# A change to a kernel

A Trainium2 kernel in raw Bass. Each change is traced through the code before it is run; then its result is given, and at the end why.

## The reference

~~~python
import numpy as np
import jax
import jax.numpy as jnp
def _softmax(x, axis=-1):
    return jax.nn.softmax(x, axis=axis)
def _gelu(x):
    return jax.nn.gelu(x, approximate=True)
def _silu(x):
    return jax.nn.silu(x)
def _sigmoid(x):
    return jax.nn.sigmoid(x)
def _layernorm(x, axis=-1, eps=1e-05):
    m = jnp.mean(x, axis=axis, keepdims=True)
    v = jnp.var(x, axis=axis, keepdims=True)
    return (x - m) / jnp.sqrt(v + eps)
def _scatter_add(tgt, idx, src, axis=0):
    return tgt.at[idx].add(src)
def _segment_sum(src, seg, n):
    return jax.ops.segment_sum(src, seg, n)
kernel_name = 'mk_flamingo_gated_d1_seqx_r4_421739'
def setup_inputs(seed: int=0):
    np.random.seed(seed)
    _w = jnp.asarray
    def _rec_inputs():
        import jax
        import jax.numpy as jnp
        _rk = jax.random.key(seed)
        x = -0.0002928 + 1 * jax.random.normal(jax.random.fold_in(_rk, 1), (2, 1024, 256), jnp.float32)
        _lenS = 1024 - jax.random.randint(jax.random.fold_in(_rk, 7), (2,), 0, max(1, 1024 // 4) + 1, jnp.int32)
        _lenS2 = 77 - jax.random.randint(jax.random.fold_in(_rk, 8), (2,), 0, max(1, 77 // 4) + 1, jnp.int32)
        _ctx_1024P = jax.random.normal(jax.random.fold_in(_rk, 11), (2, 16, 256), jnp.float32)
        _ctx_1024c = jax.random.dirichlet(jax.random.fold_in(_rk, 511), 0.3 * jnp.ones((16,), jnp.float32), (2, 77))
        _ctx_1024t = jnp.einsum('bsk,bkd->bsd', _ctx_1024c, _ctx_1024P)
        _ctx_1024t = _ctx_1024t * jax.lax.rsqrt(jnp.mean(jnp.square(_ctx_1024t)) + 1e-12) * 0.953939
        ctx_1024 = -1.39393e-06 + 0.999914 * (_ctx_1024t + 0.3 * jax.random.normal(jax.random.fold_in(_rk, 611), (2, 77, 256), jnp.float32))
        fside_BxS2_0 = jax.random.uniform(jax.random.fold_in(_rk, 12), (2, 77), jnp.float32, 0.0, 0.999833)
        _g = jax.random.normal(jax.random.fold_in(_rk, 9001), (2, 1), jnp.float32)
        _g = jnp.sign(_g) * jnp.maximum(jnp.abs(_g), 1.0) + (_g == 0) * 1.0
        g_xattn = _g[0]
        g_ffn = _g[1]
        return (x, ctx_1024, fside_BxS2_0, g_xattn, g_ffn)
    x, ctx_1024, fside_BxS2_0, g_xattn, g_ffn = _rec_inputs()
    def _L0_xattn_setup():
        import jax, jax.numpy as jnp
        import numpy as np
        B, NQ, S, D = (2, 512, 512, 256)
        H, HD, OUT = (16, 64, 256)
        key = jax.random.key(seed)
        ks = jax.random.split(key, 8)
        scale = 1.0 / np.sqrt(D)
        return {'queries': jax.random.normal(ks[0], (B, NQ, D), jnp.float32), 'keys': jax.random.normal(ks[1], (B, S, D), jnp.float32), 'values': jax.random.normal(ks[2], (B, S, D), jnp.float32), 'indicators': jax.random.uniform(ks[3], (B, S), jnp.float32), 'Wq': jax.random.normal(ks[4], (D, H * HD), jnp.float32) * scale, 'Wk': jax.random.normal(ks[5], (D, H * HD), jnp.float32) * scale, 'Wv': jax.random.normal(ks[6], (D, H * HD), jnp.float32) * scale, 'Wo': jax.random.normal(ks[7], (H * HD, OUT), jnp.float32) * scale}
    _L0_xattn_all = _L0_xattn_setup()
    _L0_xattn_in = {k: v for k, v in _L0_xattn_all.items() if k in ('Wq', 'Wk', 'Wv', 'Wo')}
    del _L0_xattn_all
    def _L0_ffn_setup():
        import jax, jax.numpy as jnp
        import numpy as np
        B, S, H, F, E = (4, 512, 256, 1024, 8)
        key = jax.random.key(seed)
        ks = jax.random.split(key, 8)
        s = 1.0 / np.sqrt(H)
        sf = 1.0 / np.sqrt(F)
        return {'x': jax.random.normal(ks[0], (B, S, H), jnp.float32), 'wr': jax.random.uniform(ks[1], (H, E), jnp.float32, -s, s), 'br': jax.random.uniform(ks[2], (E,), jnp.float32, -s, s), 'w1': jax.random.uniform(ks[3], (E, H, F), jnp.float32, -s, s), 'b1': jax.random.uniform(ks[4], (E, F), jnp.float32, -s, s), 'w2': jax.random.uniform(ks[5], (E, F, H), jnp.float32, -sf, sf), 'b2': jax.random.uniform(ks[6], (E, H), jnp.float32, -sf, sf)}
    _L0_ffn_all = _L0_ffn_setup()
    _L0_ffn_in = {k: v for k, v in _L0_ffn_all.items() if k in ('wr', 'br', 'w1', 'b1', 'w2', 'b2')}
    del _L0_ffn_all
    return {'x': x, 'ctx_1024': ctx_1024, 'fside_BxS2_0': fside_BxS2_0, 'g_xattn': g_xattn, 'g_ffn': g_ffn, 'L0_xattn_Wq': _L0_xattn_in['Wq'], 'L0_xattn_Wk': _L0_xattn_in['Wk'], 'L0_xattn_Wv': _L0_xattn_in['Wv'], 'L0_xattn_Wo': _L0_xattn_in['Wo'], 'L0_ffn_wr': _L0_ffn_in['wr'], 'L0_ffn_br': _L0_ffn_in['br'], 'L0_ffn_w1': _L0_ffn_in['w1'], 'L0_ffn_b1': _L0_ffn_in['b1'], 'L0_ffn_w2': _L0_ffn_in['w2'], 'L0_ffn_b2': _L0_ffn_in['b2']}
def reference(x, ctx_1024, fside_BxS2_0, g_xattn, g_ffn, L0_xattn_Wq, L0_xattn_Wk, L0_xattn_Wv, L0_xattn_Wo, L0_ffn_wr, L0_ffn_br, L0_ffn_w1, L0_ffn_b1, L0_ffn_w2, L0_ffn_b2):
    import jax
    import jax.numpy as jnp
    def _L0_xattn_ref(queries, keys, values, indicators, Wq, Wk, Wv, Wo):
        import jax, jax.numpy as jnp
        import numpy as np
        B, NQ, S, D = (2, 512, 512, 256)
        H, HD, OUT = (16, 64, 256)
        b, nq, _ = queries.shape
        s = keys.shape[1]
        Q = (queries @ Wq).reshape(b, nq, H, HD).transpose(0, 2, 1, 3)
        K = (keys @ Wk).reshape(b, s, H, HD).transpose(0, 2, 1, 3)
        V = (values @ Wv).reshape(b, s, H, HD).transpose(0, 2, 1, 3)
        scores = jnp.einsum('bhqd,bhkd->bhqk', Q, K) / jnp.sqrt(jnp.float32(HD))
        probs = jax.nn.softmax(scores, axis=-1)
        probs = probs * indicators[:, None, None, :]
        ctx = jnp.einsum('bhqk,bhkd->bhqd', probs, V)
        ctx = ctx.transpose(0, 2, 1, 3).reshape(b, nq, H * HD)
        return ctx @ Wo
    def _L0_ffn_ref(x, wr, br, w1, b1, w2, b2):
        import jax, jax.numpy as jnp
        import numpy as np
        B, S, H, F, E = (4, 512, 256, 1024, 8)
        scores = jnp.einsum('bsh,he->bse', x, wr) + br
        expert_id = jnp.argmax(scores, axis=-1)
        h = jnp.einsum('bsh,ehf->ebsf', x, w1) + b1[:, None, None, :]
        h = jax.nn.gelu(h, approximate=False)
        y = jnp.einsum('ebsf,efh->ebsh', h, w2) + b2[:, None, None, :]
        one_hot = jax.nn.one_hot(expert_id, E, dtype=x.dtype)
        out = jnp.einsum('ebsh,bse->bsh', y, one_hot)
        return out
    x = x + jnp.tanh(g_xattn[0]) * _L0_xattn_ref(_layernorm(x, axis=-1), ctx_1024, ctx_1024, fside_BxS2_0, L0_xattn_Wq, L0_xattn_Wk, L0_xattn_Wv, L0_xattn_Wo)
    x = x + jnp.tanh(g_ffn[0]) * _L0_ffn_ref(_layernorm(x, axis=-1), L0_ffn_wr, L0_ffn_br, L0_ffn_w1, L0_ffn_b1, L0_ffn_w2, L0_ffn_b2)
    return x
_drawn_inputs = setup_inputs
def setup_inputs(seed=0):
    import zlib
    import numpy as np
    out = dict(_drawn_inputs(seed))
    spreads = {}
    factors = {'L0_ffn_b1': 5.142, 'L0_ffn_b2': 3.649}
    for name, (base, spread) in spreads.items():
        noise = np.random.default_rng([zlib.crc32(name.encode()), seed]).standard_normal(out[name].shape)
        drawn = base * np.exp(spread * noise) if base else spread * noise
        out[name] = jnp.asarray(drawn.astype(out[name].dtype))
    for name, factor in factors.items():
        out[name] = (out[name] * factor).astype(out[name].dtype)
    return out
~~~

## The kernel

This version passes the check below. Parts that the changes do not touch are left out, as marked.

~~~python
import concourse.bass as bass
from concourse import mybir
from contextlib import ExitStack
F32 = mybir.dt.float32
F16 = mybir.dt.float16
BF16 = mybir.dt.bfloat16
I32 = mybir.dt.int32
U32 = mybir.dt.uint32
ALU = mybir.AluOpType
ACT = mybir.ActivationFunctionType
X_AXIS = mybir.AxisListType.X
P = 128
EPS = 1e-5
def gated_cross_attention_then_routed_ffn(nc, x, ctx_in, ind, g_attn, g_ffn, wq, wk, wv, wo,
                                          wr, br, w1, b1, w2, b2, out):
    B, NQ, D = x.shape
    KEYS = ctx_in.shape[1]
    HD = 64
    H = wq.shape[1] // HD
    NE, _, F = w1.shape
    DK = D // P
    FC = F // P
    PAIRS = H // 2
    HK = H * KEYS
    KC = -(-HK // P)
    HKP = KC * P
    T = B * NQ // P
    assert B == 2 and D == 256 and T == 16 and F == 1024 and NE == 8
    HPB = 512 // KEYS
    BANKS = [(h0, min(HPB, H - h0)) for h0 in range(0, H, HPB)]
    NB = len(BANKS)
    PPB = HPB // 2
    SC_A = 64.0
    SC_P = 1024.0
    SC_VW = 16.0
    SC_W1 = 64.0
    SC_W2 = 256.0
    NTOK = B * NQ
    CAP = NTOK + P
    NT = (NTOK + NE * (P - 1)) // P
    ROWS = 4
    RW = D + 4
    PAD_ID = 4095.0
    rowbuf = nc.dram_tensor("rowbuf", (NE * CAP + P, RW), F32, kind="Internal").ap()
    PK = 2 * KEYS
    spans = [[(a, c * P - a * PK) for a in range(PAIRS) if -P < c * P - a * PK < PK] for c in range(KC)]
    OFF = -min(o for chunk in spans for _, o in chunk)
    WID = OFF + P + max(o for chunk in spans for _, o in chunk)
    outf = out.rearrange("b n d -> (b n) d")
    FLAG = 5
    ctx = ExitStack()
    with ctx:
        def sb(name, shape, dt):
            return ctx.enter_context(nc.sbuf_tensor(name, shape, dt))
        def sem(name):
            return ctx.enter_context(nc.semaphore(name))
        WE = 2 * F
        WALL = sb("WALL", [P, NE, 4, WE], F16)
        wflat = WALL[:, :, :, :].rearrange("p e q n -> p (e q n)")
        EXP = 4 * WE
        def early(expert, n, off=0):
            a = expert * EXP + 2 * off
            return wflat[:, a:a + 2 * n].bitcast(F32)
        NBD = PAIRS * B * 2 * KEYS
# ... lines 65 to 81 left out
        stage = sb("stage", [P, 2, WE], F32)
# ... lines 83 to 140 left out
        GROUP = 4
        DIGITS = GROUP + 2
        QP = -(-(NT + FLAG) // GROUP)
        assert NE ** DIGITS < 2 ** 24
        epad = sb("epad", [P, GROUP * QP + DIGITS], F32)
        qacc = sb("qacc", [P, 2, QP], F32)
        qtab = sb("qtab", [P, QP], I32)
        sc1 = ctx.enter_context(nc.sbuf_tensor("padrow", [P, RW], F32))
        inner = ExitStack()
        def sbi(name, shape, dt):
            return inner.enter_context(nc.sbuf_tensor(name, shape, dt))
        xth = sbi("xth", [P, DK, T * P], F16)
        xtl = sbi("xtl", [P, DK, T * P], F16)
        vwh = sbi("vwh", [P, B, KC, D], F16)
        vwl = sbi("vwl", [P, B, KC, D], F16)
        pth = sbi("pth", [P, 2, KC, P], F16)
        ptl = sbi("ptl", [P, 2, KC, P], F16)
        xr = sbi("xr", [P, 2, D], F32)
        xn2 = sbi("xn2", [P, D], F32)
        xt2 = sbi("xt2", [P, DK, P], F32)
        inner.close()
        inner = ExitStack()
        b2t = sbi("b2t", [P, NE, D], F32)
        ra = sbi("ra", [P, 2, RW], F32)
        rb = sbi("rb", [P, 2, RW], F32)
        xnf = sbi("xnf", [P, 2, D], F32)
        fxh = sbi("fxh", [P, 2, DK, P], F16)
        fxl = sbi("fxl", [P, 2, DK, P], F16)
        hid = sbi("hid", [P, 2, FC, P], F32)
        hh = sbi("hh", [P, 2, FC, P], F16)
        hl = sbi("hl", [P, 2, FC, P], F16)
        yt = sbi("yt", [P, D], F32)
        yo = sbi("yo", [P, 2, D], F32)
        inner.close()
        ps = [ctx.enter_context(nc.psum_tensor(f"ps{i}", [P, 512], F32)) for i in range(8)]
        S = ps[0:NB]
        PT = ps[3:6]
        O = ps[6]
        R = ps[7]
        RT, RS, RP = R[:, 0:D], R[:, D:D + NE], O[:, D:D + NE]
        CPB = 4
        PTB = [(c0, min(CPB, KC - c0)) for c0 in range(0, KC, CPB)]
        ld_ctx, ld_wk, ld_wv, ld_wq, ld_wo = (sem(n) for n in ("ld_ctx", "ld_wk", "ld_wv", "ld_wq", "ld_wo"))
        ld_x = [sem("ld_x0"), sem("ld_x1")]
        ld_small = sem("ld_small")
        ld_b1 = sem("ld_b1")
        consts = sem("consts")
        passed = sem("passed")
        const_id = sem("const_id")
        bd_zero = sem("bd_zero")
        filled = sem("filled")
        act_out = sem("act_out")
        dve_out = sem("dve_out")
        gate_ok = sem("gate_ok")
        vsc_ok = sem("vsc_ok")
        ln1_st = sem("ln1_st")
        ln1_mv = sem("ln1_mv")
        ln1_ve = sem("ln1_ve")
        ln1_rs = sem("ln1_rs")
# ... lines 200 to 234 left out
        s_rk = sem("s_rk")
        s_po = sem("s_po")
        s_ct = sem("s_ct")
        row_free = [sem(f"row_free{r}") for r in range(ROWS)]
        ld_xr = [sem("ld_xr0"), sem("ld_xr1")]
        w_in = [sem("w_in0"), sem("w_in1")]
        w_hi = sem("w_hi")
        w_lo = sem("w_lo")
        pad0 = sem("pad0")
        padded = sem("padded")
        pool_padded = sem("pool_padded")
        ld_b2 = sem("ld_b2")
        tab = sem("tab")
        tabs_ok = sem("tabs_ok")
        n_ok = sem("n_ok")
        ld_ra = [sem("ld_ra0"), sem("ld_ra1")]
        ld_rb = [sem("ld_rb0"), sem("ld_rb1")]
        f_xn = sem("f_xn")
        f_xt = sem("f_xt")
        f_xh = sem("f_xh")
        f_xl = sem("f_xl")
        f_h = sem("f_h")
        f_ge = sem("f_ge")
        f_hh = sem("f_hh")
        f_hl = sem("f_hl")
        f_y = sem("f_y")
        f_t1 = sem("f_t1")
        f_yo = sem("f_yo")
        f_id = sem("f_id")
        f_sc = [sem("f_sc0"), sem("f_sc1")]
        block = ctx.enter_context(nc.Block())
        NCONSTS = 13
        def wait(eng, s, v):
            if not isinstance(v, int) or v > 0:
                eng.wait_ge(s, v)
        def wait_apart(eng, s, v):
            wait(eng, s, v)
            eng.sem_inc(passed, 1)
        LAG = 4
        PEEL = 8
        def steps(eng, body):
            for s in range(PEEL):
                body(s, s % ROWS)
            with eng.Fori(PEEL // ROWS, T // ROWS) as q:
                for r in range(ROWS):
                    body(ROWS * q + r, r)
            for s in range(T, T + LAG):
                body(s, s % ROWS)
        VWF = KC // 2
        VW_STEPS = {0: range(0, 3), 1: range(3, VWF)}
        def vw_parts(s):
            return [(B - 1, i, i, ps[6 + i % 2]) for i in VW_STEPS.get(s, ())] if isinstance(s, int) else []
        def vw_at(i, b):
            return [v[:, b, 2 * i:2 * i + 2, :].rearrange("p c d -> p (c d)") for v in (vwh, vwl)]
        def has(s, lag):
            return not isinstance(s, int) or 0 <= s - lag < T
        FPEEL = 12
        def fsteps(eng, body):
            for s in range(FPEEL):
                body(s, s % GROUP)
            with eng.Fori(FPEEL // GROUP, NT // GROUP) as q:
                for r in range(GROUP):
                    body(GROUP * q + r, r)
            for s in range(NT - NT % GROUP, NT + FLAG):
                body(s, s % GROUP)
        PAD_SPLIT = (3, 6)
        FIRST = 4
        def fhas(s, lag):
            return not isinstance(s, int) or 0 <= s - lag < NT
        NP = 2 * NE
        AT_STEP = {1: 0, 2: 1, 3: 2, 16: 3, 17: 4, 18: 5, 19: 6}
        BETWEEN = range(len(AT_STEP), len(AT_STEP) + 0)
        AT_FSTEP = {p - BETWEEN.stop + 3: p for p in range(BETWEEN.stop, NP)}
        assert max(AT_FSTEP) < FPEEL
        def load_piece(p):
            if p >= 2:
                nc.sync.wait_ge(w_hi, p - 1)
                nc.sync.wait_ge(w_lo, p - 1)
            if p % 2 == 0:
                src, dst = w1[p // 2].rearrange("(k p) n -> p k n", p=P), stage[:, 0, :].rearrange(
                    "p (k n) -> p k n", k=DK)
            else:
                src, dst = w2[p // 2].rearrange("(c p) d -> p c d", p=P), stage[:, 1, :].rearrange(
                    "p (c d) -> p c d", c=FC)
            nc.sync.dma_start(dst, src).then_inc(w_in[p % 2], 16)
        def high_of_piece(p):
            nc.scalar.wait_ge(w_in[p % 2], 16 * (p // 2 + 1))
            nc.scalar.activation(WALL[:, p // 2, 2 * (p % 2), :], stage[:, p % 2, :], ACT.Copy,
                                 scale=(SC_W1, SC_W2)[p % 2]).then_inc(w_hi, 1)
        def low_of_piece(p):
            nc.vector.wait_ge(w_hi, p + 1)
            nc.vector.scalar_tensor_tensor(WALL[:, p // 2, 2 * (p % 2) + 1, :], stage[:, p % 2, :],
                                           (SC_W1, SC_W2)[p % 2], WALL[:, p // 2, 2 * (p % 2), :],
                                           ALU.mult, ALU.subtract).then_inc(w_lo, 1)
        fills = [("ctxT", 0, "D")]
        fills += [("k", g, "D") for g in range(NB)]
        fills += [("wqT", g, "AD"[g % 2]) for g in range(4)]
        fills += [("b1", 0, "D")]
        fills += [("a", (b, k, g), "D") for b in range(B) for k in range(DK) for g in range(NB)]
        fills += [("v", g, "D") for g in range(NB)]
        fills += [("x", g, "D") for g in range(T // 2)]
        fills += [("vw", (b, i), "D") for b in range(B - 1) for i in range(KC // 2)]
        released = []
        n_rel = {"A": 0, "D": 0}
        for kind, _, who in fills:
            n_rel[who] += 1
            released.append((who, n_rel[who]))
        hi_done = sem("hi_done")
        his = {}
        for n, (kind, _, _) in enumerate(fills):
            if kind in ("a", "x", "vw"):
                his[n] = len(his) + 1
        of_kind = {}
        for n, (kind, arg, _) in enumerate(fills):
            of_kind.setdefault(kind, []).append(n)
        LN1_AT = (of_kind["a"][5], of_kind["a"][11])
        def emptied(eng, n):
            who, v = released[n]
            eng.wait_ge(act_out if who == "A" else dve_out, v)
        def all_emptied(eng, kind):
            for who in "AD":
                v = max([released[n][1] for n in of_kind[kind] if released[n][0] == who], default=0)
                if v:
                    eng.wait_ge(act_out if who == "A" else dve_out, v)
        @block.sync
        def _(sp):
# ... lines 361 to 386 left out
            def load_rows(t, buf, sems):
                r = sp.value_load(rtab[0:1, bass.ds(t, 1)], min_val=0, max_val=NE * CAP)
                sp.dma_start(buf, rowbuf[bass.ds(r, P), :]).then_inc(sems, 16)
# ... lines 390 to 397 left out
            def fbody(s, quad):
                par = quad % 2
                if not isinstance(s, int) or FIRST <= s + 1 < NT:
                    wait(sp, f_xn, s)
                    load_rows(s + 1, ra[:, 1 - par, :], ld_ra[1 - par])
                if fhas(s, 4):
                    t = s - 4
                    wait(sp, f_yo, t - 1)
                    wait(sp, f_id, t - 1)
                    load_rows(t, rb[:, par, :], ld_rb[par])
                if isinstance(s, int) and s in AT_FSTEP and AT_FSTEP[s] + 2 < NP:
                    load_piece(AT_FSTEP[s] + 2)
            fsteps(sp, fbody)
        @block.gpsimd
        def _(pool):
# ... lines 413 to 450 left out
            def body(s, quad):
# ... lines 452 to 455 left out
                if has(s, 0):
                    pool.wait_ge(s_rz, s + 1)
                    pv = probs[:, par, 0:HK].rearrange("p (h k) -> p h k", h=H)
                    pool.tensor_tensor(pv, pv, rz[:, par, :].unsqueeze(2).to_broadcast([P, H, KEYS]),
                                       ALU.mult).then_inc(s_nm, 1)
                if has(s, 4):
                    wait_apart(pool, s_po, s - 4 + 1)
# ... lines 463 to 469 left out
            def fbody(s, quad):
                par = quad % 2
                if fhas(s, 2):
# ... lines 473 to 475 left out
                    pool.tensor_tensor(hl[:, par, :, :], hid[:, par, :, :], hh[:, par, :, :],
                                       ALU.subtract).then_inc(f_hl, 1)
                if fhas(s, 5):
                    pool.wait_ge(f_id, s - 5 + 1)
# ... lines 480 to 488 left out
        def _(act):
# ... lines 490 to 498 left out
            for n, (kind, arg, who) in enumerate(fills):
# ... lines 500 to 502 left out
                elif kind == "wqT" and who == "A":
                    act.wait_ge(filled, n + 1)
                    act.activation(wqT[:, 2 * arg:2 * arg + 2, :].rearrange("p a d -> p (a d)"),
                                   bank[:, :], ACT.Copy).then_inc(act_out, 1)
                elif kind == "a":
                    b, k, g = arg
                    h0, nh = BANKS[g]
                    act.wait_ge(filled, n + 1)
                    act.activation(ah[:, b, k, h0 * KEYS:(h0 + nh) * KEYS], bank[:, 0:nh * KEYS],
                                   ACT.Copy, scale=SC_A / HD ** 0.5).then_inc(hi_done, 1)
                elif kind == "x":
                    act.wait_ge(filled, n + 1)
                    act.activation(xth[:, :, 2 * arg * P:(2 * arg + 2) * P],
                                   bank[:, :].rearrange("p (k m) -> p k m", k=DK), ACT.Copy).then_inc(hi_done, 1)
                elif kind == "vw":
                    b, i = arg
                    act.wait_ge(filled, n + 1)
                    act.activation(vwh[:, b, 2 * i:2 * i + 2, :].rearrange("p c d -> p (c d)"), bank[:, :],
                                   ACT.Copy).then_inc(hi_done, 1)
                for half, at in enumerate(LN1_AT):
                    if n == at:
                        act.wait_ge(ln1_nr, half + 1)
                        for t in range(half * T // 2, (half + 1) * T // 2):
                            act.activation(xn[:, t, :], xall[:, t, :], ACT.Identity, bias=nmr1[:, t:t + 1],
                                           scale=rstd1[:, t:t + 1]).then_inc(ln1_xn, 1)
            def body(s, quad):
                par = quad % 2
                if has(s, 0):
                    wait(act, s_pt, NB * (s - 1))
                    wait(act, s_rz, s - 1)
                    for g, (h0, nh) in enumerate(BANKS):
# ... lines 534 to 540 left out
                        for b, i, n, bank in vw_parts(s)[g:(g + 1 if g < NB - 1 else VWF)]:
                            act.wait_ge(vw_full, n + 1)
                            act.activation(vw_at(i, b)[0], bank[:, :], ACT.Copy).then_inc(vw_hi, 1)
                if has(s, 2):
                    t = s - 2
# ... lines 546 to 549 left out
                    else:
                        src = x[bt, bass.ds((t - bt) * (P // 2), P), :]
                    act.dma_start(xr[:, par, :], src).then_inc(ld_xr[par], 16)
                if has(s, 1):
                    t = s - 1
                    wait(act, s_pv, t - 1)
                    for g, (c0, n) in enumerate(PTB):
                        act.wait_ge(s_pt, NB * t + g + 1)
                        act.activation(pth[:, 1 - par, c0:c0 + n, :].rearrange("p c m -> p (c m)"),
                                       PT[g][:, 0:n * P], ACT.Copy, scale=SC_P).then_inc(s_ph, 1)
                if isinstance(s, int) and s in AT_STEP and s < T:
                    high_of_piece(AT_STEP[s])
                if has(s, 3):
                    act.wait_ge(s_t2, s - 3 + 1)
                    wait(act, s_ro, s - 3)
                    act.activation(xt2[:, :, :].rearrange("p k m -> p (k m)"), RT, ACT.Copy).then_inc(s_tc, 1)
                if isinstance(s, int) and s in AT_STEP and s >= T:
                    if s == T:
# ... lines 568 to 578 left out
            def fbody(s, quad):
                par = quad % 2
                if fhas(s, 1):
# ... lines 582 to 584 left out
                    act.activation(fxh[:, 1 - par, :, :].rearrange("p k m -> p (k m)"), ps[1 - par][:, 0:D],
                                   ACT.Copy).then_inc(f_xh, 1)
                if fhas(s, 2):
                    t = s - 2
# ... lines 589 to 602 left out
        def _(pe):
            pe.wait_ge(consts, NCONSTS)
            for n, (kind, arg, who) in enumerate(fills):
# ... lines 606 to 615 left out
                elif kind in "kv":
                    if arg == 0:
                        emptied(pe, of_kind["ctxT"][0])
                        pe.wait_ge(ld_wk if kind == "k" else ld_wv, 16)
                    w = wk_s if kind == "k" else wv_s
                    pairs = range(arg * PPB, min((arg + 1) * PPB, PAIRS))
# ... lines 622 to 664 left out
            def router(s):
                if has(s, 4):
                    t = s - 4
                    pe.wait_ge(s_tc, t + 1)
                    for k in range(DK):
                        ins = pe.matmul(RS, xt2[:, k, :], wr_s[:, k, :], start=(k == 0), stop=(k == DK - 1))
                    ins.then_inc(s_ro, 1)
            def body(s, quad):
# ... lines 673 to 705 left out
                if has(s, 2):
                    t = s - 2
                    if isinstance(s, int) and s <= B + 1:
                        pe.wait_ge(vw_lo, VWF)
                    wait(pe, s_x2, t)
                    pb = par
                    for g, (c0, n) in enumerate(PTB):
                        pe.wait_ge(s_pl, NB * t + g + 1)
                        for c in range(c0, c0 + n):
                            for i, (l, r) in enumerate(((pth, vwh), (pth, vwl), (ptl, vwh))):
                                ins = pe.matmul(O[:, 0:D], l[:, pb, c, :], r[:, pb, c, :],
                                                start=(c == 0 and i == 0), stop=(c == KC - 1 and i == 2))
                    ins.then_inc(s_pv, 1)
                if has(s, 4):
# ... lines 720 to 733 left out
            packed = [None]
            def part_of(e, at, n):
                return wflat[:, at:at + (NE - 1) * EXP + n][:, bass.ds(e * EXP, n)]
            def fbody(s, quad):
                par = quad % 2
# ... lines 739 to 742 left out
                def e_of(digit):
                    return packed[0] // NE ** digit % NE
                if fhas(s, 1):
                    t = s - 1
                    pe.wait_ge(f_xn, t + 1)
                    wait(pe, f_xl, t - 1)
                    for k in range(DK):
                        ins = pe.transpose(ps[1 - par][:, k * P:(k + 1) * P], xnf[:, 1 - par, k * P:(k + 1) * P],
                                           ident[:, :])
                    ins.then_inc(f_xt, 1)
                if fhas(s, 4):
                    t = s - 4
                    e_out = e_of(quad)
                    if isinstance(s, int) and s < FPEEL:
                        pe.wait_ge(w_lo, 2 * e_out + 2)
                    pe.wait_ge(f_hl, t + 1)
                    wait(pe, f_yo, t - 1)
                if fhas(s, 2):
                    t = s - 2
                    e_in = e_of(2 + quad)
                    if isinstance(s, int) and s < FPEEL:
                        pe.wait_ge(w_lo, 2 * e_in + 1)
                    pe.wait_ge(f_xl, t + 1)
                    wait(pe, f_ge, 2 * (t - 1))
                for c in range(FC):
                    if fhas(s, 2):
                        hb = ps[2 + 2 * par + c // (FC // 2)]
                        dst = hb[:, (c % (FC // 2)) * P:(c % (FC // 2) + 1) * P]
                        for k in range(DK):
                            for i, (q, r) in enumerate(((0, fxh), (0, fxl), (1, fxh))):
                                ins = pe.matmul(dst, part_of(e_in, q * WE + k * F + c * P, P),
                                                r[:, par, k, :],
                                                start=(k == 0 and i == 0), stop=(k == DK - 1 and i == 2))
                        if c % (FC // 2) == FC // 2 - 1:
                            ins.then_inc(f_h, 1)
                    if fhas(s, 4):
                        for i, (l, q) in enumerate(((hh, 2), (hh, 3), (hl, 2))):
                            ins = pe.matmul(ps[6 + par][:, 0:D], l[:, par, c, :],
                                            part_of(e_out, q * WE + c * D, D),
                                            start=(c == 0 and i == 0), stop=(c == FC - 1 and i == 2))
                        if c == FC - 1:
                            ins.then_inc(f_y, 1)
                if isinstance(s, int) and s == FPEEL - 1:
                    pe.wait_ge(w_lo, NP)
            fsteps(pe, fbody)
        @block.vector
        def _(dve):
            dve.memset(bd_all, 0.0).then_inc(bd_zero, 1)
            dve.wait_ge(bd_zero, 1)
            def evacuate(n):
                kind, arg, who = fills[n]
                if who != "D":
                    return
                bank = ps[n % 8]
                dve.wait_ge(filled, n + 1)
                if kind == "ctxT":
                    ins = dve.tensor_copy(ctxT[:, :, :].rearrange("p k m -> p (k m)"), bank[:, 0:DK * B * KEYS])
                elif kind == "k":
                    a0, a1 = arg * PPB, min((arg + 1) * PPB, PAIRS)
                    for j in range(2):
                        rows = slice(j * HD, (j + 1) * HD)
                        ins = dve.tensor_copy(kbd[rows, a0:a1, :, j, :],
                                              bank[rows, 0:(a1 - a0) * B * KEYS].rearrange(
                                                  "p (a b k) -> p a b k", b=B, k=KEYS))
                elif kind == "v":
                    a0, a1 = arg * PPB, min((arg + 1) * PPB, PAIRS)
                    for j in range(2):
                        rows = slice(j * HD, (j + 1) * HD)
                        for b in range(B):
                            ins = dve.tensor_tensor(
                                vb[b][rows, a0:a1, OFF + j * KEYS:OFF + (j + 1) * KEYS],
                                bank[rows, 0:(a1 - a0) * B * KEYS].rearrange(
                                    "p (a b k) -> p a b k", b=B, k=KEYS)[:, :, b, :],
                                vsc[rows, b, :].unsqueeze(1).to_broadcast([HD, a1 - a0, KEYS]), ALU.mult)
                elif kind == "wqT":
                    ins = dve.tensor_copy(wqT[:, 2 * arg:2 * arg + 2, :].rearrange("p a d -> p (a d)"), bank[:, :])
                elif kind == "b1":
                    ins = dve.tensor_copy(b1c[:, :], bank[:, 0:NE * FC])
                elif kind == "a":
                    b, k, g = arg
# ... lines 823 to 825 left out
                    ins = dve.scalar_tensor_tensor(al[:, b, k, cols], bank[:, 0:nh * KEYS], SC_A / HD ** 0.5,
                                                   ah[:, b, k, cols], ALU.mult, ALU.subtract)
                elif kind == "x":
                    m = slice(2 * arg * P, (2 * arg + 2) * P)
                    dve.wait_ge(hi_done, his[n])
                    ins = dve.tensor_tensor(xtl[:, :, m], bank[:, :].rearrange("p (k m) -> p k m", k=DK),
                                            xth[:, :, m], ALU.subtract)
                elif kind == "vw":
                    b, i = arg
                    dve.wait_ge(hi_done, his[n])
                    ins = dve.tensor_tensor(vwl[:, b, 2 * i:2 * i + 2, :].rearrange("p c d -> p (c d)"), bank[:, :],
                                            vwh[:, b, 2 * i:2 * i + 2, :].rearrange("p c d -> p (c d)"),
                                            ALU.subtract)
                ins.then_inc(dve_out, 1)
            for n in range(of_kind["a"][0]):
# ... lines 841 to 843 left out
            def statistics(half):
                h = slice(half * T // 2, (half + 1) * T // 2)
                dve.wait_ge(ld_x[half], 32)
                for t in range(h.start, h.stop):
                    dve.bn_stats(bst1[:, t, :], xall[:, t, :]).then_inc(ln1_st, 1)
                for t in range(h.start, h.stop):
                    dve.wait_ge(ln1_st, t + 1)
                    dve.bn_aggr(mv[:, t, :], bst1[:, t, :]).then_inc(ln1_mv, 1)
                dve.wait_ge(ln1_mv, h.stop)
                dve.tensor_scalar(rstd1[:, h], mv[:, h, 1], EPS, None, ALU.add).then_inc(ln1_ve, 1)
            def shift(half):
                h = slice(half * T // 2, (half + 1) * T // 2)
                dve.wait_ge(ln1_rs, half + 1)
                dve.scalar_tensor_tensor(nmr1[:, h], mv[:, h, 0], -1.0, rstd1[:, h], ALU.mult, ALU.mult)\
                    .then_inc(ln1_nr, 1)
            statistics(0)
            dve.wait_ge(gate_ok, 1)
            dve.tensor_scalar(vsc[:, :, :].rearrange("p b k -> p (b k)"), ind_b[:, :], gates[:, 2:3], SC_VW,
                              ALU.mult, ALU.mult).then_inc(vsc_ok, 1)
            for i, n in enumerate(of_kind["a"]):
                if i == 2:
# ... lines 865 to 875 left out
            def body(s, quad):
                par = quad % 2
                t3, t4, other, r3 = s - 3, s - 4, 1 - par, (quad + 1) % ROWS
                def largest(g):
                    h0, nh = BANKS[g]
                    dve.wait_ge(s_sc, NB * s + g + 1)
                    dve.tensor_reduce(mx[:, h0:h0 + nh],
                                      S[g][:, 0:nh * KEYS].rearrange("p (h k) -> p h k", k=KEYS),
                                      X_AXIS, ALU.max).then_inc(s_mx, 1)
                def negated(g):
                    h0, nh = BANKS[g]
                    dve.wait_ge(s_mx, NB * s + g + 1)
                    dve.tensor_scalar(nb[:, h0:h0 + nh], mx[:, h0:h0 + nh], -1.0 / SC_A, None, ALU.mult)\
                        .then_inc(s_nb, 1)
# ... lines 890 to 896 left out
                if has(s, 3):
                    dve.wait_ge(s_pv, t3 + 1)
                    dve.wait_ge(ld_xr[other], (t3 - other) * 8 + 16)
                    wait(dve, row_free[r3], (t3 - r3) * (16 // ROWS))
                    dve.scalar_tensor_tensor(row[:, r3, 0:D], O[:, 0:D], 1.0 / (SC_P * SC_VW), xr[:, other, :],
                                             ALU.mult, ALU.add).then_inc(s_x2, 1)
                if has(s, 0):
                    largest(NB - 1)
                if has(s, 4):
                    dve.wait_ge(s_ro, t4 + 1)
                    dve.tensor_tensor(sc8[:, :], RS, br_b[:, :], ALU.add).then_inc(s_sb, 1)
                if has(s, 0):
                    negated(NB - 1)
# ... lines 910 to 915 left out
                if has(s, 3):
                    dve.tensor_scalar(row[:, r3, D + 2:D + 3], row[:, r3, D + 2:D + 3], float(ROWS // B * P), None,
                                      ALU.add).then_inc(ids_ok, 1)
                if has(s, 4):
                    dve.wait_ge(s_ix, t4 + 1)
# ... lines 921 to 931 left out
                if has(s, 3):
                    dve.wait_ge(s_ag, t3 + 1)
                    dve.tensor_scalar(ve2[:, :], mv2[:, 1:2], EPS, None, ALU.add).then_inc(s_ve, 1)
                if has(s, 3):
                    dve.wait_ge(s_rs, t3 + 1)
                    dve.scalar_tensor_tensor(row[:, r3, D + 1:D + 2], mv2[:, 0:1], -1.0, row[:, r3, D:D + 1],
                                             ALU.mult, ALU.mult).then_inc(s_nr, 1)
                    wait(dve, s_t2, t3)
                    dve.wait_ge(s_nr, t3 + 1)
                    dve.tensor_scalar(xn2[:, :], row[:, r3, 0:D], row[:, r3, D:D + 1], row[:, r3, D + 1:D + 2],
                                      ALU.mult, ALU.add).then_inc(s_xn, 1)
                if isinstance(s, int) and s - 1 in AT_STEP and s < T:
                    low_of_piece(AT_STEP[s - 1])
                for b, i, n, bank in vw_parts(s):
                    dve.wait_ge(vw_hi, n + 1)
                    hi, lo = vw_at(i, b)
                    dve.tensor_tensor(lo, bank[:, :], hi, ALU.subtract).then_inc(vw_lo, 1)
                if has(s, 0):
                    dve.wait_ge(s_ex, NB * (s + 1))
                    dve.reciprocal(rz[:, par, :], z[:, par, :]).then_inc(s_rz, 1)
                if has(s, 4):
                    dve.wait_ge(s_px, t4 + 1)
                    dve.tensor_tensor_reduce(junk8[:, :], onehot[:, :], RP, 1.0, 0.0, ALU.mult, ALU.add,
                                             rank[:, :]).then_inc(s_rk, 1)
                    dve.tensor_tensor(seen[:, :], seen[:, :], onehot[:, :], ALU.add).then_inc(s_ct, 1)
                    dve.wait_ge(s_rk, t4 + 1)
                    dve.scalar_tensor_tensor(pos[:, quad, :], idxf[:, :], float(CAP), rank[:, :],
                                             ALU.mult, ALU.add).then_inc(s_po, 1)
                if has(s, 1):
                    t = s - 1
                    for g, (c0, n) in enumerate(PTB):
                        dve.wait_ge(s_ph, NB * t + g + 1)
                        dve.scalar_tensor_tensor(ptl[:, other, c0:c0 + n, :].rearrange("p c m -> p (c m)"),
                                                 PT[g][:, 0:n * P], SC_P,
                                                 pth[:, other, c0:c0 + n, :].rearrange("p c m -> p (c m)"),
                                                 ALU.mult, ALU.subtract).then_inc(s_pl, 1)
                if isinstance(s, int) and s - 1 in AT_STEP and T < s < T + LAG - 1:
                    low_of_piece(AT_STEP[s - 1])
            steps(dve, body)
            tabn = [0]
            def link(ins):
                tabn[0] += 1
                ins.then_inc(tab, 1)
                dve.wait_ge(tab, tabn[0])
            dve.wait_ge(n_ok, 1)
            v = lambda t, a, b: t[:, 0:a * b].rearrange("p (a b) -> p a b", a=a)
            link(dve.tensor_tensor(v(tA, NE, T), RP.unsqueeze(2).to_broadcast([P, NE, T]), k128[:, :, :],
                                   ALU.is_gt))
            dve.tensor_tensor(ptab[:, :], RP, ecap[:, :], ALU.add)
            dve.scalar_tensor_tensor(ppos[:, :], RP, lane[:, 0:1], ecap[:, :], ALU.add, ALU.add)
            link(dve.tensor_reduce(nt_e[:, :], v(tA, NE, T), X_AXIS, ALU.add))
            link(dve.tensor_tensor(v(tA, NE, NE), nt_e[:, :].unsqueeze(1).to_broadcast([P, NE, NE]),
                                   incl[:, :, :], ALU.mult))
            link(dve.tensor_reduce(cum_e[:, :], v(tA, NE, NE), X_AXIS, ALU.add))
            link(dve.tensor_tensor(v(tA, NT, NE), cum_e[:, :].unsqueeze(1).to_broadcast([P, NT, NE]),
                                   jrow[:, :, :], ALU.is_le))
            dve.tensor_reduce(ej[:, :], v(tA, NT, NE), X_AXIS, ALU.add)
            link(dve.tensor_tensor(v(tB, NT, NE), v(tA, NT, NE),
                                   nt_e[:, :].unsqueeze(1).to_broadcast([P, NT, NE]), ALU.mult))
            link(dve.tensor_reduce(sj[:, :], v(tB, NT, NE), X_AXIS, ALU.add))
            dve.tensor_scalar(vj[:, :], ej[:, :], float(NE), float(P), ALU.is_lt, ALU.mult)
            dve.tensor_scalar(epad[:, 4:4 + NT], ej[:, :], float(NE - 1), None, ALU.min)
            link(dve.tensor_tensor(kj[:, :], jrow[:, :, 0], sj[:, :], ALU.subtract))
            link(dve.tensor_tensor(kj[:, :], kj[:, :], vj[:, :], ALU.mult))
            dve.tensor_scalar(etab[:, :], ej[:, :], float(NE - 1), None, ALU.min)
            digit = lambda d: epad[:, d:d + GROUP * QP].rearrange("p (q g) -> p q g", g=GROUP)[:, :, 0]
            acc = digit(DIGITS - 1)
            for d in range(DIGITS - 2, -1, -1):
                to = qacc[:, d % 2, :] if d else qtab[:, :]
                link(dve.scalar_tensor_tensor(to, acc, float(NE), digit(d), ALU.mult, ALU.add))
                acc = to
            link(dve.scalar_tensor_tensor(rtab[:, :], ej[:, :], float(CAP), kj[:, :], ALU.mult, ALU.add))
            dve.memset(junk8[:, 0:1], 0.0).then_inc(tabs_ok, 1)
            for p in (AT_STEP[T + LAG - 2], AT_STEP[T + LAG - 1], *BETWEEN):
                low_of_piece(p)
            def fbody(s, quad):
                par = quad % 2
                if fhas(s, 0):
                    wait(dve, f_xt, s - 1)
                    dve.wait_ge(ld_ra[par], (s - par) * 8 + 16)
                    dve.tensor_scalar(xnf[:, par, :], ra[:, par, 0:D], ra[:, par, D:D + 1], ra[:, par, D + 1:D + 2],
                                      ALU.mult, ALU.add).then_inc(f_xn, 1)
                if fhas(s, 5):
                    t, other = s - 5, 1 - par
                    e = dve.value_load(etab[0:1, bass.ds(t, 1)], min_val=0, max_val=NE - 1)
                    dve.wait_ge(f_y, t + 1)
                    if isinstance(s, int) and t == 0:
                        dve.wait_ge(ld_b2, 16)
                    wait(dve, f_yo, t)
                    dve.scalar_tensor_tensor(yt[:, :], ps[6 + other][:, 0:D], 1.0 / SC_W2,
                                             b2t[:, :, :].rearrange("p e d -> p (e d)")[:, bass.ds(e * D, D)],
                                             ALU.mult, ALU.add).then_inc(f_t1, 1)
                    dve.wait_ge(ld_rb[other], (t - other) * 8 + 16)
                    wait(dve, f_sc[other], (t - other) * 8)
                    dve.tensor_copy(ids[:, other, :], rb[:, other, D + 2:D + 3]).then_inc(f_id, 1)
                    dve.wait_ge(f_t1, t + 1)
                    dve.scalar_tensor_tensor(yo[:, other, :], yt[:, :], gates[:, 3:4], rb[:, other, 0:D],
                                             ALU.mult, ALU.add).then_inc(f_yo, 1)
                if fhas(s, 1):
                    t = s - 1
                    dve.wait_ge(f_xh, t + 1)
                    dve.tensor_tensor(fxl[:, 1 - par, :, :].rearrange("p k m -> p (k m)"), ps[1 - par][:, 0:D],
                                      fxh[:, 1 - par, :, :].rearrange("p k m -> p (k m)"),
                                      ALU.subtract).then_inc(f_xl, 1)
                if fhas(s, 2):
                    t = s - 2
                    dve.wait_ge(f_ge, 2 * (t + 1))
                    wait(dve, f_y, t - 1)
                    dve.tensor_copy(hh[:, par, :, :], hid[:, par, :, :]).then_inc(f_hh, 1)
                if isinstance(s, int) and s in AT_FSTEP:
                    low_of_piece(AT_FSTEP[s])
            fsteps(dve, fbody)
_INS = ['x', 'ctx_1024', 'fside_BxS2_0', 'g_xattn', 'g_ffn', 'L0_xattn_Wq', 'L0_xattn_Wk', 'L0_xattn_Wv',
        'L0_xattn_Wo', 'L0_ffn_wr', 'L0_ffn_br', 'L0_ffn_w1', 'L0_ffn_b1', 'L0_ffn_w2', 'L0_ffn_b2']
_OUTS = [((2, 1024, 256), 'float32')]
def kernel(**inputs):
    import numpy as _np
    import concourse.bacc as _bacc
    from concourse import mybir as _mybir
    from concourse.bass_utils import run_bass_kernel_spmd as _run
    nc = _bacc.Bacc("TRN2", target_bir_lowering=False, num_devices=1)
    arrays, args = {}, []
    for name in _INS:
        a = _np.ascontiguousarray(inputs[name])
        arrays[f"in_{name}_dram"] = a
        args.append(nc.dram_tensor(f"in_{name}_dram", a.shape, _mybir.dt.from_np(a.dtype), kind="ExternalInput").ap())
    for i, (shape, dtype) in enumerate(_OUTS):
        dt = _mybir.dt.from_np(_np.dtype(dtype))
        args.append(nc.dram_tensor(f"out_{i}_dram", shape, dt, kind="ExternalOutput").ap())
    gated_cross_attention_then_routed_ffn(nc, *args)
    r = _run(nc, [arrays], core_ids=[0])
    got = tuple(r.results[0][f"out_{i}_dram"] for i in range(len(_OUTS)))
    return got[0]
~~~

## The check

Each version is built for the chip and then run in the instruction-level simulator with its race detector on. The run must end, and the outputs must be finite and agree with the reference within bounds. A version can fail by a data race, a semaphore race, a deadlock, NaN or inf, wrong values, a read of memory that it has not written, or a refusal by the build. The simulator fills memory that was never written with NaN and refuses most reads of bytes that still belong to an earlier tile.

## Change 1, to the kernel above

~~~diff
--- before.py
+++ after.py
@@ -302,7 +302,7 @@
         def fhas(s, lag):
             return not isinstance(s, int) or 0 <= s - lag < NT
         NP = 2 * NE
-        AT_STEP = {1: 0, 2: 1, 3: 2, 16: 3, 17: 4, 18: 5, 19: 6}
+        AT_STEP = {1: 0, 2: 1, 3: 2, 7: 3, 16: 4, 17: 5, 18: 6, 19: 7}
         BETWEEN = range(len(AT_STEP), len(AT_STEP) + 0)
         AT_FSTEP = {p - BETWEEN.stop + 3: p for p in range(BETWEEN.stop, NP)}
         assert max(AT_FSTEP) < FPEEL
~~~

### Trace

1. The single hunk changes `AT_STEP`: piece 3 moves from step 16 to step 7, pieces 4, 5, 6 move to 16, 17, 18, and piece 7 enters at 19. Derived: `BETWEEN` becomes range(8, 8). `AT_FSTEP` becomes {3: 8, ..., 10: 15}. Touched: `WALL`, `stage`, and semaphores `w_in`, `w_hi`, `w_lo`. No allocation changes.

2. Is the assert met? `assert max(AT_FSTEP) < FPEEL` compares 10 with 12. It holds, and all eight `AT_FSTEP` keys lie in the peeled steps, where `s` is an int.

3. Which steps have an int `s` in `steps`? `for s in range(PEEL)` gives 0 to 7, `eng.Fori(PEEL // ROWS, T // ROWS)` gives q = 2, 3, so 8 to 15 are symbolic, and the tail gives 16 to 19. Step 7 is the last peeled step.

4. High halves on ScalarE: `if isinstance(s, int) and s in AT_STEP and s < T: high_of_piece(AT_STEP[s])` fires at 1, 2, 3 and 7 for pieces 0 to 3. The branch for `s >= T` guards steps 16 to 19, pieces 4 to 7, though its body is partly left out. Piece 3's high half is issued, writing `WALL[:, 1, 2, :]`.

5. Low halves on VectorE: `if isinstance(s, int) and s - 1 in AT_STEP and s < T: low_of_piece(AT_STEP[s - 1])`. At s = 2, 3, 4 it issues pieces 0, 1, 2. For key 7 it needs s = 8, but that step is in the `Fori` body, where `isinstance(s, int)` is false. At s = 7 itself the test looks at key 6, which is absent. Nothing is issued for piece 3 there.

6. Does any other line issue piece 3's low half? The tail condition `T < s < T + LAG - 1` admits s = 17 and 18: pieces 4 and 5. After the tables, `(AT_STEP[T + LAG - 2], AT_STEP[T + LAG - 1], *BETWEEN)` is (6, 7). In `fbody`, `AT_FSTEP` gives 8 to 15. The printed lists cover 0, 1, 2, 4, ..., 15, which is fifteen calls. The old table had s = 17 pick up key 16, so piece 3 was included and sixteen calls were made. The omitted lines 890–896, 910–915 and 921–931 on VectorE cannot be read; the printed call sites are the ones keyed to this table.

7. Do the waits depend on the count? `low_of_piece` ends in `.then_inc(w_lo, 1)`, so `w_lo` can end at 15. On TensorE: `if isinstance(s, int) and s == FPEEL - 1: pe.wait_ge(w_lo, NP)` with NP = 16. Step 11 is peeled, so the wait is built. No printed line gives a sixteenth increment. TensorE then stops for ever, `f_xt`, `f_h` and `f_y` cease, and VectorE and the other engines halt behind it.

8. Would loading stall sooner? `load_piece(p)` waits for `w_hi` and `w_lo` at `p - 1`. Load 4 needs 3, met by lows 0, 1, 2. Load 5 needs `w_lo` 4, which now comes only from low 4, at step 17. High 4 has load 4, so low 4 can run and release load 5. Likewise load 15 needs 14, reached after low 14. The chain crawls rather than closing by itself.

9. Is something bad read first? TensorE reads `part_of(e_out, q * WE + c * D, D)` with q = 3. For expert 1 the gate is `w_lo` ≥ 4, now met by low 4 rather than low 3. So `WALL[:, 1, 3, :]` may be consumed unwritten by the split. Whether those bytes hold earlier data through `early` depends on left-out lines 65–81. If never written they are NaN; if they were used by `early`, they are finite leftovers.

10. Does high 3 at step 7 overwrite live early data? Users of expert 1's second half are among the left-out allocations, so this stays open.

11. Ranking: the missing increment makes `w_lo` stop at 15 against a wait for 16, on every schedule. The unwritten read in step 9 and the overlap in step 10 are possible only. The forecast is a hang at the last peeled expert step or before.

Verdict before the run: it deadlocks (chance of passing: 3 in 100).

### Result

The version produced NaN or inf.

~~~text
NonfiniteError: WALL has 220 nan elements, 0.67138671875%
~~~

## Trying a fix

Steps 5, 6 and 9 found it: low piece 3 is never issued, so `WALL[:, 1, 3, :]` keeps leftovers. 220 at 0.67138671875% means 32768 elements, one 128 by 256 `w2` operand. Key 7 is the fault; key 6 keeps piece 3 early and both halves peeled.

~~~diff
--- before.py
+++ after.py
@@ -303,5 +303,5 @@
             return not isinstance(s, int) or 0 <= s - lag < NT
         NP = 2 * NE
-        AT_STEP = {1: 0, 2: 1, 3: 2, 7: 3, 16: 4, 17: 5, 18: 6, 19: 7}
+        AT_STEP = {1: 0, 2: 1, 3: 2, 6: 3, 16: 4, 17: 5, 18: 6, 19: 7}
         BETWEEN = range(len(AT_STEP), len(AT_STEP) + 0)
         AT_FSTEP = {p - BETWEEN.stop + 3: p for p in range(BETWEEN.stop, NP)}
~~~

With key 6 the high half is built at step 6 and the low half at step 7, both integers, so `w_lo` reaches 16 in piece order and the expert 1 gate of 4 means low 3. The failing run wrote high 3 at step 7 without a reported race. The new risk is early data still live in `WALL[:, 1, 3, :]`, or left-out lines that load or guard pieces. Early data is likely dead after the first steps. Chance of passing: 86 in 100.

The patched version passed the check.

The pass confirms that the `AT_STEP` patch cures the fault: both halves of piece 3 now fall in peeled steps, in the simulator; the patched version was not run on a chip. It gives up one step of the change's placement, 6 in place of 7, and adds no wait. The try guessed that early data was likely dead and left-out lines would agree; the pass reports no conflict.

## Why change 1 failed

For a key of `AT_STEP` below `T`, the high half is issued at the key and the low half one step later, and both tests ask for an int `s`. So a key below `T` needs its successor below `PEEL` too, as `steps` and `if isinstance(s, int) and s - 1 in AT_STEP and s < T` show. Before the change, keys 1, 2 and 3 had peeled successors, and key 16 had its low half in the tail at s = 17.

By the code a chip is harmed too: a weight half is missing, and `pe.wait_ge(w_lo, NP)` asks for 16 where 15 come (not run).

The trace in hindsight. Steps 5 to 7 found the missing low half and the count of 15. Step 9 even found the read, but went wrong at "if they were used by `early`, they are finite leftovers". Finite float32 bytes need not be finite as float16: `early` does `.bitcast(F32)` on a float16 tensor, so a half-word with exponent bits all ones and a nonzero fraction reads as NaN. A wholly unwritten operand would be all NaN, so leftovers of this kind are likely, though the message does not say whose they are.

Step 11 then called this read possible only. The printed order says otherwise: the wait for `NP` stands at the end of step 11, after the matmuls with lag 4, those of output tiles 0 to 7. Any expert 1 tile among them reads the missing half before the hang. Expert 0 would have to fill all eight tiles, or expert 1 have no tile, to prevent that, and the gate of 4 was already shown to be met by low 4.

The second fault, the hang, is absent from the patched version, which issues all sixteen lows. The overlap asked about in step 10 was not reported in either run.

To carry over. When a step table drives paired work one step apart, check that both the key and the key plus one fall in unrolled steps. If one producer drops out, see which count-based gate a later producer satisfies in its place, and what the stale bytes mean in the reader's dtype, before ranking the final hang first.
